# A change to a kernel

A Trainium2 kernel in raw Bass. Each change is traced through the code before it is run; then its result is given, and at the end why.

## The inputs

From the reference program:

~~~python
kernel_name = 'mk_macaron_d2_jaxref_r8_4b9b11'
~~~

The reference program's inputs, by name, type and shape:

~~~text
L0_attn_x: float32 [8, 512, 128]
L0_attn_ln1_g: float32 [128]
L0_attn_ln1_b: float32 [128]
L0_attn_ln2_g: float32 [128]
L0_attn_ln2_b: float32 [128]
L0_attn_Wq: float32 [128, 128]
L0_attn_bq: float32 [128]
L0_attn_Wk: float32 [128, 128]
L0_attn_bk: float32 [128]
L0_attn_Wv: float32 [128, 128]
L0_attn_bv: float32 [128]
L0_attn_Wi: float32 [128, 1]
L0_attn_bi: float32 [1]
L0_attn_Wf: float32 [128, 1]
L0_attn_bf: float32 [1]
L0_attn_Wo: float32 [128, 128]
L0_attn_bo: float32 [128]
L0_attn_W1: float32 [128, 384]
L0_attn_b1: float32 [384]
L0_attn_W2: float32 [384, 128]
L0_attn_b2: float32 [128]
L0_ffn_norm_w: float32 [128]
L0_ffn_w1: float32 [512, 128]
L0_ffn_w3: float32 [512, 128]
L0_ffn_w2: float32 [128, 512]
L0_ffn_gate_w: float32 [8, 128]
L0_ffn_a1: float32 [8, 16, 128]
L0_ffn_b1: float32 [8, 512, 16]
L0_ffn_a3: float32 [8, 16, 128]
L0_ffn_b3: float32 [8, 512, 16]
L0_ffn_a2: float32 [8, 16, 512]
L0_ffn_b2: float32 [8, 128, 16]
L1_attn_Wk: float32 [128, 128]
L1_attn_Wq: float32 [128, 128]
L1_attn_Wv: float32 [128, 128]
L1_attn_Wa: float32 [128, 128]
L1_attn_Wb: float32 [128, 128]
L1_ffn_centroids: float32 [8, 128]
L1_ffn_ln_g: float32 [8, 128]
L1_ffn_ln_b: float32 [8, 128]
L1_ffn_w1: float32 [8, 128, 512]
L1_ffn_b1: float32 [8, 512]
L1_ffn_w2: float32 [8, 512, 128]
L1_ffn_b2: float32 [8, 128]
~~~

## The kernel

This version passes the check below. Parts that the changes do not touch are left out, as marked.

~~~python
from contextlib import ExitStack
import numpy as np
import concourse.bass as bass
from concourse import mybir
F32 = mybir.dt.float32
F32R = mybir.dt.float32r
BF16 = mybir.dt.bfloat16
I32 = mybir.dt.int32
ALU = mybir.AluOpType
ACT = mybir.ActivationFunctionType
AX = mybir.AxisListType.X
P = 128
T = 4
S = P * T
NCH = 8
E = 8
R = 16
J = 4
JM = 3
EPS_LN, EPS_RMS, EPS_DEN = 1e-5, 1e-6, 1e-6
LORA, LEAK = 2.0, 0.01
REGION = NCH * S + P
NT = NCH * S // P + E
EXTRA = E * REGION
NROWS = EXTRA + E * P
STAGES = [("l0f", 0), ("l0a", 0), ("l0f", 1), ("l1f", 0), ("l1a", 0), ("l1f", 1)]
class Sem:
    def __init__(self, sem, per_chunk=1):
        self.sem, self.k = sem, per_chunk
# ... lines 30 to 33 left out
    def __init__(self, c, p, q, count, unit, call, stage):
        self.c, self.p, self.g, self.h = c, p, c + count * call, q + count // unit * call
        self.gs, self.stage = c + count * stage, stage
def step(s, count, unit, lanes, call, stage, body, i=None):
    def item(s):
        if i is None:
            return Item(s, s % unit, s // unit, count, unit, call, stage) if 0 <= s < count else None
        return Item(unit * i + s, s % unit, i + s // unit, count, unit, call, stage)
    body(*[item(s - n) for n in range(lanes)])
def pipeline(eng, count, unit, lanes, call, stage, body, first=0, skip=0, early=()):
    args = (count, unit, lanes, call, stage, body)
    first = max(lanes, unit, first)
    rounds = (count - first) // unit
    for s in range(skip, first):
        step(s, *args)
    with eng.Fori(0, rounds) as i:
        for s in range(first, first + unit):
            step(s, *args, i)
    for s in range(first + unit * rounds, count + lanes - 1):
        for at, run in early:
            if at == s:
                run()
        step(s, *args)
def build(nc, d, out):
    with ExitStack() as ctx:
        def sb(name, shape, dt=F32):
            return ctx.enter_context(nc.sbuf_tensor(name, shape, dt))
        def sem(name, per_chunk=1):
            return Sem(ctx.enter_context(nc.semaphore(name)), per_chunk)
        def tok(ap):
            return ap.rearrange("p (t d) -> p t d", t=T)
        bank = [ctx.enter_context(nc.psum_tensor(f"bank{i}", [P, S], F32)) for i in range(8)]
        x = sb("x", [P, NCH * T, P])
        ident = sb("ident", [P, P]); ident_bf = sb("ident_bf", [P, P], BF16)
# ... lines 68 to 80 left out
        cen = sb("cen", [P, E]); lng = sb("lng", [P, E]); lnb = sb("lnb", [P, E])
        stats = sb("stats", [P, T, 6]); part = sb("part", [P, 4, T]); mv = [sb(f"mv{i}", [P, T, 2]) for i in range(2)]
        sc = [sb(f"sc{i}", [P, 4, T]) for i in range(2)]
        yn = [sb(f"yn{i}", [P, T, P]) for i in range(2)]
        ys = [sb(f"ys{i}", [P, T, P]) for i in range(2)]
        tT = [sb(f"tT{i}", [P, S]) for i in range(2)]
        lg = sb("lg", [P, T, E]); lg2 = sb("lg2", [P, T, E]); gt = sb("gt", [P, T, E]); pr = sb("pr", [P, T, E])
# ... lines 88 to 102 left out
        z, h2, h2T = sb("z", [P, T, P]), sb("h2", [P, T, P]), gab[1][0]
        mpre, mlk, msq, moT = mT[0] + mT[1][:1], wT[0] + wT[1][:1], ua + ud[:1], oT
        stats2 = sb("stats2", [P, T, 6]); mv2 = sb("mv2", [P, T, 2]); part2 = sb("part2", [P, 4, T]); sc2 = sb("sc2", [P, 2, T])
        lower = sb("lower", [P, P]); ones = sb("ones", [P, P]); zrow = sb("zrow", [P, P])
        region = sb("region", [P, E]); one8 = sb("one8", [P, E]); tile_i = sb("tile_i", [P, NT], I32)
        tile_no = sb("tile_no", [P, NT])
        xnT = tT
        oh1 = [sb(f"oh1{i}", [P, T, E]) for i in range(2)]
        inv = [sb(f"inv{i}", [P, T]) for i in range(2)]; invs = sb("invs", [P, T]); ala = sb("ala", [P, T]); alt = sb("alt", [P, T])
        alpha = sb("alpha", [P, NCH * T])
        nxt = sb("nxt", [P, E])
        pos = sb("pos", [P, T, E]); slot = sb("slot", [P, T]); slot_i = [sb(f"slot_i{i}", [P, T], I32) for i in range(4)]
        slots = sb("slots", [P, NCH * T]); oh_all = sb("oh_all", [P, NCH * T, E]); shift = sb("shift", [P, E])
        moved = sb("moved", [P, NCH * T, E]); offs = sb("offs", [P, NCH * T]); out_rows = sb("out_rows", [P, NCH * T], I32)
        cnt = sb("cnt", [P, E]); cnt_i = sb("cnt_i", [P, E], I32); nt_i = sb("nt_i", [P, E], I32); ntf = sb("ntf", [P, E])
        ends = sb("ends", [P, E]); jump = sb("jump", [P, E]); past = sb("past", [P, NT, E]); hop = sb("hop", [P, NT, E])
        tab = sb("tab", [P, 2, NT]); tab_e = sb("tab_e", [P, NT], I32); tab_row = sb("tab_row", [P, NT], I32)
        pad_i = sb("pad_i", [P, E], I32)
        eb2b = sb("eb2b", [P, E, P])
        xin = [sb(f"xin{i}", [P, P]) for i in range(4)]
        xlT = [sb(f"xlT{i}", [P, P]) for i in range(2)]
        hb, hbT = sil, [act_[0][0], act_[0][1]]
        ob = [sb(f"ob{i}", [P, P]) for i in range(4)]
        gslot = [sb(f"gslot{i}", [P, T], I32) for i in range(2)]
        got = [sb(f"got{i}", [P, T, P]) for i in range(2)]
        yn4 = yn + got
        rows_in = nc.dram_tensor("rows_in", [NROWS, P], F32, kind="Internal").ap()
        rows_out = nc.dram_tensor("rows_out", [NT * P, P], F32, kind="Internal").ap()
        yT, zT, pr_, pT = tT, mT[0], [act_[0][0], act_[0][1]], [act_[1][0], act_[1][1]]
        vu = [z, h2]
        mxr = sb("mxr", [P, 2]); nmx = sb("nmx", [P, 2]); rs = sb("rs", [P, 2]); rsi = sb("rsi", [P, T]); tick = sb("tick", [P, 1]); held = sb("held", [P, 3])
        with nc.sbuf_tensor("split", [P, 29 * S], F32R) as split:
# ... lines 135 to 142 left out
        whole = lambda *pairs: [(t[tuple([slice(None)] * len(d[n].shape))], d[n]) for n, t in pairs]
# ... lines 144 to 150 left out
                  (eb2b[:, :, :].rearrange("p e d -> p (e d)"), d["eb2"].to_broadcast([P, E * P]))]
        late_loads = whole(("e1", e1), ("e2", e2)) + [(eb1b[:, :, :].rearrange("p e f -> p (e f)"), d["eb1"].to_broadcast([P, E * J * P]))]
        late_loaded, ffn_loaded, weights_loaded, x0_loaded, x_loaded, x_stored = sem("late_loaded"), sem("ffn_loaded"), sem("weights_loaded"), sem("x0_loaded"), sem("x_loaded"), sem("x_stored")
        zeroed, constants = sem("zeroed"), sem("constants", 8 + 2 * E)
        prod_ready, prod_saved, scaled, spread, weight_high, weight_low = (
            sem("prod_ready"), sem("prod_saved"), sem("scaled"), sem("spread"), sem("weight_high"), sem("weight_low"))
        x_done, bn_done, stats_ready = sem("x_done"), sem("bn_done", 4), sem("stats_ready")
# ... lines 158 to 178 left out
        rank_ready, rank_read, row_steps, rows_ready = (
            sem("rank_ready"), sem("rank_read"), sem("row_steps", 3), sem("rows_ready"))
        scattered = [sem(f"scattered{i}", 16 * T) for i in range(4)]
        gslot_ready, gathered = sem("gslot_ready"), [sem(f"gathered{i}", 16 * T) for i in range(2)]
        arrived = sem("arrived")
        carried_s, carried_g = sem("carried_s"), sem("carried_g")
        routing_reset, inv_steps = sem("routing_reset"), sem("inv_steps", 2)
        ends_ready, tab_steps, tabs_ready, extra_zeroed, padded = sem("ends_ready"), sem("tab_steps", 12), sem("tabs_ready"), sem("extra_zeroed", 16), sem("padded", 16 * E)
        tile_in = [sem(f"tile_in{i}", 16) for i in range(4)]
        tile_T, xlT_saved, hid_ready, hb_ready, hbT_ready, hbT_saved, o_ready, ob_ready = (
            sem(n) for n in ("tile_T", "xlT_saved", "hid_ready", "hb_ready", "hbT_ready", "hbT_saved", "o_ready", "ob_ready"))
        tile_out = [sem(f"tile_out{i}", 16) for i in range(4)]
# ... lines 191 to 196 left out
        STEPS = [(0, 0), (1, 0), (0, 1), (1, 1), (2, 0), (3, 0), (2, 1), (3, 1)]
        LAST = [STEPS.index((j, 1)) + 1 for j in range(J)]
        BH1, BH3, BV, BOUT, BMISC = (0, 1), (2, 3), (4, 5), 6, 7
        zeros8 = zrow[:, :].unsqueeze(1).to_broadcast([P, E, P])
        SPLITS = [(a1s, a1, 1.0), (a3s, a3, 1.0), (w1s, w1, 1.0), (b1s, b1, LORA), (w3s, w3, 1.0), (b3s, b3, LORA)]
        CALLS = sum(kind == "l1f" for kind, _ in STAGES)
        AFTER = {n + 1 for n, (kind, _) in enumerate(STAGES) if kind == "l1f"}
        def expert_of(eng, tile):
            return eng.value_load(tab_e[0:1, bass.ds(tile.c, 1)], min_val=0, max_val=E - 1)
        LANES = {"l0f": 4, "l0a": 6, "l1f": 3, "l1a": 4}
        UNIT = {"l0f": 2, "l0a": 2, "l1f": 4, "l1a": 2}
        def steps_early(stage):
            if stage in (-1, len(STAGES) - 1) or STAGES[stage][0] == "l1f" or STAGES[stage + 1][0] == "l1a":
# ... lines 210 to 219 left out
        def window(eng, row, first, n, most):
            return nc.values_load_multi_w_load_instructions(row[0:1, bass.ds(first, n)], engines=(eng.engine,),
                                                            min_val=0, max_val=most)[1]
# ... lines 223 to 229 left out
        def before_stage(eng, stage):
            if stage in AFTER:
                eng.wait_ge(*ob_ready(NT * (STAGES[stage - 1][1] + 1), ago=1))
            else:
                eng.wait_ge(*x_done(NCH * stage, ago=1))
        def first_chunk(ch):
            return ch.stage == 0 and isinstance(ch.c, int) and ch.c == 0
        def xc(ch):
            return x[:, bass.ds(ch.c * T, T), :]
        def fl(ap):
            return ap.rearrange("p t d -> p (t d)")
        kept_pe, kept_act, kept_dve = [], [], []
        @block.sync
        def _(sp):
            xd = d["x"].rearrange("(n p) d -> p n d", p=P)
            sp.dma_start(x[:, 0:T, :], xd[:, 0:T, :]).then_inc(x0_loaded.sem, 16)
            for dst, src in ffn_loads:
                sp.dma_start(dst, src).then_inc(ffn_loaded.sem, 16)
            sp.dma_start(x[:, T:, :], xd[:, T:, :]).then_inc(x_loaded.sem, 16)
            for dst, src in loads:
                sp.dma_start(dst, src).then_inc(weights_loaded.sem, 16)
            sp.wait_ge(*constants(0))
            sp.dma_start(rows_in[EXTRA:, :].rearrange("(n p) d -> p n d", p=P), zeros8).then_inc(extra_zeroed.sem, 16)
            l0_stages = [n for n, (kind, _) in enumerate(STAGES) if kind == "l0f"]
            if l0_stages:
                sp.wait_ge(*x_done(NCH * l0_stages[-1] + NCH - 1))
            for dst, src in late_loads:
                sp.dma_start(dst, src).then_inc(late_loaded.sem, 16)
            for call in range(CALLS):
                sp.wait_ge(*ends_ready(call))
                for r in window(sp, pad_i, 0, E, EXTRA - P):
                    sp.dma_start(rows_in[bass.ds(r, P), :], zrow[:, :]).then_inc(padded.sem, 16)
                sp.wait_ge(*tabs_ready(call))
                sp.wait_ge(*padded(call))
                for i in range(4):
                    sp.wait_ge(*scattered[i](NCH // 4 * (call + 1), ago=1))
                if call == 0:
                    sp.wait_ge(*extra_zeroed(0))
                def load(t, b, r=None):
                    if r is None:
                        r = sp.value_load(tab_row[0:1, bass.ds(t, 1)], min_val=0, max_val=NROWS - P)
                    sp.dma_start(xin[b][:, :], rows_in[bass.ds(r, P), :]).then_inc(tile_in[b].sem, 16)
                def store(t, b):
                    sp.wait_ge(*ob_ready(t + NT * call))
                    sp.dma_start(rows_out[bass.ds(t * P, P), :], ob[b][:, :]).then_inc(tile_out[b].sem, 16)
                for b in range(4):
                    load(b, b)
                def step(t, b, r=None):
                    if not isinstance(t, int) or t + 4 < NT:
                        sp.wait_ge(*tile_T(t + NT * call))
                        load(t + 4, b, r)
                    if not isinstance(t, int) or t >= 3:
                        store(t - 3, (b + 1) % 4)
                for b in range(4):
                    step(b, b)
                with sp.Fori(0, NT // 4 - 2) as i:
                    starts = window(sp, tab_row, 4 * i + 8, 4, NROWS - P)
                    for b in range(4):
                        step(4 * i + (4 + b), b, starts[b])
                for t in range(NT - 4, NT + 3):
                    step(t, t % 4)
            o = out.rearrange("a s d -> (a s) d").rearrange("(n p) d -> p n d", p=P)
            with sp.Fori(0, NCH) as c:
                sp.wait_ge(*(arrived(c + NCH * (CALLS - 1)) if STAGES[-1][0] == "l1f" else x_done(c + NCH * (len(STAGES) - 1))))
                sp.dma_start(o[:, bass.ds(c * T, T), :], x[:, bass.ds(c * T, T), :]).then_inc(x_stored.sem, 16)
            sp.wait_ge(x_stored.sem, 16 * NCH)
        @block.tensor
        def _(pe):
# ... lines 298 to 478 left out
            def expert(n0, n1, n2, n3):
                e_n1, e_n3 = experts(pe, kept_pe, n0, n3, n1, n3)
                if n1 is not None:
                    p, e = n1.p % 2, e_n1
                    pe.wait_ge(*xlT_saved(n1.g))
                    pe.wait_ge(*hb_ready(n1.g, ago=2))
                    mm(bank[p][:, :], xlT[p][:, :], e1[:, bass.ds(e, 1), :].rearrange("p a f -> p (a f)"),
                       start=True, stop=True).then_inc(hid_ready.sem, 1)
                if n0 is not None:
                    pe.wait_ge(*tile_in[n0.p](n0.h))
                    pe.wait_ge(*xlT_saved(n0.g, ago=2))
                    tr(bank[4 + n0.p % 2][:, 0:P], xin[n0.p][:, :], ident[:, :]).then_inc(tile_T.sem, 1)
                if n2 is not None:
                    p = n2.p % 2
                    pe.wait_ge(*hb_ready(n2.g))
                    pe.wait_ge(*hbT_saved(n2.g, ago=2))
                    for j in range(J):
                        last = tr(bank[2 + p][:, j * P:(j + 1) * P], hb[p][:, j * P:(j + 1) * P], ident[:, :])
                    last.then_inc(hbT_ready.sem, 1)
                if n3 is not None:
                    p, e = n3.p % 2, e_n3
                    pe.wait_ge(*hbT_saved(n3.g))
                    pe.wait_ge(*ob_ready(n3.g, ago=2))
                    for j in range(J):
                        last = mm(bank[6 + p][:, 0:P], hbT[p][:, j * P:(j + 1) * P],
                                  e2[:, bass.ds(e, 1), j, :].rearrange("p a d -> p (a d)"), start=j == 0, stop=j == J - 1)
                    last.then_inc(o_ready.sem, 1)
            def l1_attn(nx, st, pre, main):
                def rows(n):
                    if main is None:
                        return
                    g, p = main.g, main.p
                    if n < T:
                        pe.wait_ge(*exp_done(g, n - 1))
                        mm(bank[n % 2][:, :], zT[p][:, n * P:(n + 1) * P], yT[p][:, :], start=True, stop=True
                           ).then_inc(sc_ready.sem, 1)
                    if 1 <= n <= T:
                        k = (n - 1) % 2
                        pe.wait_ge(*exp_done(g, n))
                        pe.wait_ge(*pT_saved(g, n - 2))
                        transpose4(2 + k, lambda t: pr_[k][:, t * P:(t + 1) * P]).then_inc(pT_ready.sem, 1)
                    if n >= 2:
                        k = n % 2
                        pe.wait_ge(*pT_saved(g, n - 1))
                        pe.wait_ge(*ao_done(g, n - 3))
                        for t in range(T):
                            last = mm(bank[4 + k][:, 0:P], pT[k][:, t * P:(t + 1) * P], vu[p][:, t, :],
                                      start=t == 0, stop=t == T - 1)
                        last.then_inc(ao_ready.sem, 1)
# ... lines 528 to 558 left out
        def _(act):
# ... lines 560 to 664 left out
            def expert(n0, n1, n2, n3):
                e_n0, = experts(act, kept_act, n0, n3, n0)
                if n0 is not None:
                    p, e = n0.p % 2, e_n0
                    act.wait_ge(*tile_T(n0.g))
                    act.wait_ge(*hid_ready(n0.g, ago=2))
                    af(xlT[p][:, :], bank[4 + p][:, 0:P], ACT.Identity, bias=lnb[:, bass.ds(e, 1)], scale=lng[:, bass.ds(e, 1)]
                       ).then_inc(xlT_saved.sem, 1)
                if n2 is not None:
                    p = n2.p % 2
                    act.wait_ge(*hbT_ready(n2.g))
                    act.wait_ge(*o_ready(n2.g, ago=2))
                    af(hbT[p][:, :], bank[2 + p][:, :], ACT.Relu).then_inc(hbT_saved.sem, 1)
            def l1_attn(nx, st, pre, main):
                def rows(n):
                    if main is None:
                        return
                    g = main.g
                    if n < T:
                        k = n % 2
                        act.wait_ge(*nmax_done(g, n + 1))
                        act.wait_ge(*pT_ready(g, n - 1))
                        act.wait_ge(*rsum_done(g, n - 1))
                        af(pr_[k][:, :], bank[k][:, :], ACT.Exp, bias=nmx[:, k:k + 1], accum_out=rs[:, k:k + 1]
                           ).then_inc(exp_done.sem, 1)
                    if 1 <= n <= T:
                        k = (n - 1) % 2
                        act.wait_ge(*pT_ready(g, n))
                        act.wait_ge(*ao_ready(g, n - 2))
                        af(pT[k][:, :], bank[2 + k][:, :], ACT.Copy).then_inc(pT_saved.sem, 1)
                rows(0)
                if pre is not None:
                    act.wait_ge(*transposed(pre.gs))
                    act.wait_ge(*ao_ready(pre.g, ago=2))
                    af(yT[pre.p][:, :], bank[7][:, :], ACT.Copy).then_inc(yT_saved.sem, 1)
                rows(1)
                rows(2)
                rows(3)
                if pre is not None:
                    act.wait_ge(*zT_ready(pre.g))
                    af(zT[pre.p][:, :], bank[7][:, :], ACT.Copy).then_inc(zT_saved.sem, 1)
                rows(4)
                if pre is not None:
                    act.wait_ge(*v_ready(pre.g))
                    af(fl(vu[pre.p]), bank[7][:, :], ACT.Copy).then_inc(v_saved.sem, 1)
# ... lines 710 to 718 left out
        def _(dve):
# ... lines 720 to 751 left out
            def normalise(pre, row, residual, free=None):
                if pre is None:
                    return
                p, yp = pre.p % 2, (yn4 if free else yn)[pre.p]
                dve.wait_ge(*scale_steps(pre.gs))
                dve.wait_ge(*transposed(pre.gs, ago=2))
                if free:
                    dve.wait_ge(*free)
                    v.tensor_tensor(invs[:, :], sc[p][:, 2, :], sc[p][:, 3, :], ALU.mult).then_inc(inv_steps.sem, 1)
                for on, dst, r in ((residual, ys[p], 1), (True, yp, row)):
                    for t in range(T * on):
                        last = v.tensor_scalar(dst[:, t, :], xc(pre)[:, t, :], mv[p][:, t, 0:1], sc[p][:, r, t:t + 1],
                                               ALU.subtract, ALU.mult)
                last.then_inc(normed.sem, 1)
                if free:
                    dve.wait_ge(*inv_steps(pre.g, 1))
                    v.tensor_tensor(inv[p][:, :], invs[:, :], sc[p][:, 1, :], ALU.mult).then_inc(inv_steps.sem, 1)
# ... lines 769 to 787 left out
                    def link(ins, n):
                        ins.then_inc(top2_steps.sem, 1)
                        dve.wait_ge(*top2_steps(g, n))
# ... lines 791 to 850 left out
            def l0_attn(st, pre, gat, nrm, up, dn):
# ... lines 852 to 896 left out
                if dn is not None:
                    dve.wait_ge(*mback_ready(dn.g))
                    dve.wait_ge(*z_added(dn.g))
                    v.tensor_tensor(xc(dn), tok(bank[4][:, :]), xc(dn), ALU.add).then_inc(x_done.sem, 1)
                statistics(st, EPS_LN)
            def route(st, pre, srt):
                normalise(pre, 3, True, scattered[pre.p](pre.h, ago=1) if pre is not None else None)
                if srt is not None:
                    g, p = srt.g, srt.p % 2
                    def link(ins, n):
                        ins.then_inc(top1_steps.sem, 1)
                        dve.wait_ge(*top1_steps(g, n))
# ... lines 909 to 924 left out
                if srt is not None:
# ... lines 926 to 930 left out
                    v.tensor_tensor(nxt[:, :], bank[5][:, T * E:T * E + E], nxt[:, :], ALU.add).then_inc(rank_read.sem, 1)
                    v.tensor_tensor(pos[:, :, :], pos[:, :, :], oh1[p][:, :, :], ALU.mult).then_inc(row_steps.sem, 1)
                    dve.wait_ge(*row_steps(g, 2))
                    v.tensor_reduce(slot[:, :], pos[:, :, :], AX, ALU.add).then_inc(row_steps.sem, 1)
                    dve.wait_ge(*row_steps(g, 3))
                    dve.wait_ge(*scattered[srt.p](srt.h, ago=1))
                    v.tensor_copy(slot_i[srt.p][:, :], slot[:, :]).then_inc(rows_ready.sem, 1)
                    v.tensor_copy(slots[:, bass.ds(srt.c * T, T)], slot[:, :])
                    v.tensor_copy(oh_all[:, bass.ds(srt.c * T, T), :], oh1[p][:, :, :])
                    dve.wait_ge(*alpha_tanh(g))
                    v.tensor_scalar(alpha[:, bass.ds(srt.c * T, T)], alt[:, :], 0.25, 0.25, ALU.mult, ALU.add
                                    ).then_inc(alpha_ready.sem, 1)
            def tables(call):
                def link(ins, n):
                    ins.then_inc(tab_steps.sem, 1)
                    dve.wait_ge(*tab_steps(call, n))
                dve.wait_ge(*alpha_ready(NCH * call + NCH - 1))
                v.tensor_copy(pad_i[:, :], nxt[:, :]).then_inc(ends_ready.sem, 1)
                link(v.tensor_tensor(cnt[:, :], nxt[:, :], region[:, :], ALU.subtract), 1)
# ... lines 950 to 957 left out
                v.tensor_reduce(tab[:, 0, :], past[:, :, :], AX, ALU.add)
                link(v.tensor_tensor(hop[:, :, :], past[:, :, :], over_e(jump[:, :]), ALU.mult), 7)
                link(v.tensor_reduce(tab[:, 1, :], hop[:, :, :], AX, ALU.add), 8)
                link(v.tensor_tensor(shift[:, :], ends[:, :], ntf[:, :], ALU.subtract), 9)
                link(v.scalar_tensor_tensor(shift[:, :], shift[:, :], float(P), region[:, :], ALU.mult, ALU.subtract), 10)
                link(v.tensor_tensor(moved[:, :, :], oh_all[:, :, :], over_e(shift[:, :], NCH * T), ALU.mult), 11)
                link(v.tensor_reduce(offs[:, :], moved[:, :, :], AX, ALU.add), 12)
                v.tensor_tensor(out_rows[:, :], slots[:, :], offs[:, :], ALU.add)
                v.tensor_scalar(tab_e[:, :], tab[:, 0, :], float(E - 1), None, ALU.min)
                v.scalar_tensor_tensor(tab_row[:, :], tile_no[:, :], float(P), tab[:, 1, :], ALU.mult, ALU.add
                                       ).then_inc(tabs_ready.sem, 1)
            def expert(n0, n1, n2, n3):
                e_n1, e_n3 = experts(dve, kept_dve, n0, n3, n1, n3)
                if n1 is not None:
                    p, e = n1.p % 2, e_n1
                    dve.wait_ge(*hid_ready(n1.g))
                    dve.wait_ge(*hbT_ready(n1.g, ago=2))
                    v.tensor_tensor(hb[p][:, :], bank[p][:, :], eb1b[:, bass.ds(e, 1), :].rearrange("p a f -> p (a f)"), ALU.add
                                    ).then_inc(hb_ready.sem, 1)
                if n3 is not None:
                    p, e = n3.p % 2, e_n3
                    dve.wait_ge(*o_ready(n3.g))
                    dve.wait_ge(*tile_out[n3.p](n3.h, ago=1))
                    v.tensor_tensor(ob[n3.p][:, :], bank[6 + p][:, 0:P], eb2b[:, bass.ds(e, 1), :].rearrange("p a d -> p (a d)"), ALU.add
                                    ).then_inc(ob_ready.sem, 1)
            def fetch(nx):
                if nx is None:
                    return
                dve.wait_ge(*gathered[nx.p](nx.h, ago=1))
                v.tensor_copy(gslot[nx.p][:, :], out_rows[:, bass.ds(nx.c * T, T)]).then_inc(gslot_ready.sem, 1)
            def arrive(ch):
                if ch is None:
                    return
                dve.wait_ge(*gathered[ch.p](ch.h))
                for t in range(T):
                    xt = xc(ch)[:, t, :]
                    last = v.scalar_tensor_tensor(xt, got[ch.p][:, t, :], alpha[:, bass.ds(ch.c * T + t, 1)], xt,
                                                  ALU.mult, ALU.add)
                last.then_inc(arrived.sem, 1)
                dve.wait_ge(*arrived(ch.g))
            def l1_attn(nx, st, pre, main):
                def rows(n):
                    if main is None:
                        return
                    g = main.g
                    if n < T:
                        k = slice(n % 2, n % 2 + 1)
                        dve.wait_ge(*sc_ready(g, n + 1))
                        dve.wait_ge(*exp_done(g, n - 1))
                        v.tensor_reduce(mxr[:, k], bank[n % 2][:, :], AX, ALU.max).then_inc(max_done.sem, 1)
                        dve.wait_ge(*max_done(g, n + 1))
                        v.tensor_scalar(nmx[:, k], mxr[:, k], -1.0, None, ALU.mult).then_inc(nmax_done.sem, 1)
                    if 1 <= n <= T:
                        k = slice((n - 1) % 2, (n - 1) % 2 + 1)
                        dve.wait_ge(*exp_done(g, n))
                        v.reciprocal(rsi[:, n - 1:n], rs[:, k]).then_inc(rsum_done.sem, 1)
                    if n >= 2:
                        dve.wait_ge(*rsum_done(g, n - 1))
                        dve.wait_ge(*ao_ready(g, n - 1))
                        xi = xc(main)[:, n - 2, :]
                        v.scalar_tensor_tensor(xi, bank[4 + n % 2][:, 0:P], rsi[:, n - 2:n - 1], xi, ALU.mult, ALU.add
                                               ).then_inc(ao_done.sem, 1)
                rows(0)
                normalise(pre, 1, False)
                fetch(nx)
                rows(1)
                rows(2)
                rows(3)
# ... lines 1026 to 1034 left out
            for stage, (kind, call) in enumerate(STAGES):
# ... lines 1036 to 1039 left out
                if kind == "l1f":
                    tables(call)
                    dve.wait_ge(*tabs_ready(call))
                    dve.wait_ge(late_loaded.sem, 16 * len(late_loads))
                    pipeline(dve, NT, 4, 4, call, stage, expert, first=5)
            if STAGES[-1][0] == "l1f":
                def last_chunks(nx, ch):
                    fetch(nx)
                    arrive(ch)
                pipeline(dve, NCH, 2, 2, CALLS - 1, stage, last_chunks)
        @block.gpsimd
        def _(pool):
            pool.memset(ident[:, :], 0.0).then_inc(zeroed.sem, 1)
            pool.wait_ge(zeroed.sem, 1)
            pool.affine_select(out=ident[:, :], in_=ident[:, :], compare_op=ALU.not_equal, fill=1.0, base=0,
                               pattern=[[-1, P]], channel_multiplier=1).then_inc(constants.sem, 1)
            pool.memset(neghalf[:, :], -0.5).then_inc(constants.sem, 1)
            pool.wait_ge(constants.sem, 1)
            pool.tensor_copy(ident_bf[:, :], ident[:, :]).then_inc(constants.sem, 1)
            for e in range(E):
                pool.memset(pri[:, :, e:e + 1], float(E - e)).then_inc(constants.sem, 1)
            for e in range(E):
                pool.memset(region[:, e:e + 1], float(e * REGION)).then_inc(constants.sem, 1)
            pool.memset(one8[:, :], 1.0).then_inc(constants.sem, 1)
            pool.memset(zrow[:, :], 0.0).then_inc(constants.sem, 1)
            pool.memset(ones[:, :], 1.0).then_inc(constants.sem, 1)
            pool.memset(lower[:, :], 1.0).then_inc(zeroed.sem, 1)
            pool.wait_ge(zeroed.sem, 2)
            pool.affine_select(out=lower[:, :], in_=lower[:, :], compare_op=ALU.is_gt, fill=0.0, base=0,
                               pattern=[[1, P]], channel_multiplier=-1).then_inc(constants.sem, 1)
            pool.iota(tile_i[:, :], pattern=[[1, NT]], base=0, channel_multiplier=0).then_inc(zeroed.sem, 1)
            pool.wait_ge(zeroed.sem, 3)
            pool.tensor_copy(tile_no[:, :], tile_i[:, :]).then_inc(constants.sem, 1)
            pool.wait_ge(*constants(0))
            def scales(st, rows=(1, 3)):
                if st is None:
                    return
                pool.wait_ge(*stats_ready(st.gs))
                pool.wait_ge(*normed(st.gs, ago=2))
                for r in rows:
                    pool.tensor_tensor(sc[st.p % 2][:, r, :], sc[st.p % 2][:, r - 1, :], neghalf[:, :], ALU.pow
                                       ).then_inc(scale_steps.sem, 2 // len(rows))
            def l0_ffn(st, pre, main, tail):
                def total(j):
# ... lines 1084 to 1135 left out
            def carry_wait(ready, g, done, n):
                pool.wait_ge(*done(g, ago=1))
                pool.wait_ge(*ready(g))
                pool.tensor_tensor(out=held[:, n:n + 1], in0=one8[:, 0:1], in1=one8[:, 0:1], op=ALU.mult).then_inc(done.sem, 1)
            def route(st, pre, srt):
                scales(st)
                if srt is not None:
                    carry_wait(rows_ready, srt.g, carried_s, 1)
                    for t in range(T):
                        pool.indirect_dma_start(rows_in[:, :], bass.IndirectOffsetOnAxis(slot_i[srt.p][:, t:t + 1], 0),
                                                yn4[srt.p][:, t, :], None).then_inc(scattered[srt.p].sem, 16)
            def gather(nx):
                if nx is None:
                    return
                carry_wait(gslot_ready, nx.g, carried_g, 2)
                for t in range(T):
                    pool.indirect_dma_start(got[nx.p][:, t, :], None, rows_out[:, :],
                                            bass.IndirectOffsetOnAxis(gslot[nx.p][:, t:t + 1], 0)).then_inc(gathered[nx.p].sem, 16)
            def l1_attn(nx, st, pre, main):
                gather(nx)
                scales(st, rows=(1,))
            for stage, (kind, call) in enumerate(STAGES):
                run_stage(pool, stage, {"l0f": l0_ffn, "l0a": l0_attn, "l1f": route, "l1a": l1_attn})
                if kind == "l1f":
                    for b in range(4):
                        pool.wait_ge(*tile_out[b](NT // 4 * (call + 1), ago=1))
            if STAGES[-1][0] == "l1f":
                pipeline(pool, NCH, 2, 2, CALLS - 1, stage, lambda nx, ch: gather(nx))
def kernel(**inputs):
    import concourse.bacc as bacc
    from concourse.bass_utils import run_bass_kernel_spmd as run
    i = {n: np.asarray(a) for n, a in inputs.items()}
    f, a, m, t = "L0_ffn_", "L0_attn_", "L1_ffn_", "L1_attn_"
    D = P
# ... lines 1170 to 1191 left out
    d = {n: nc.dram_tensor(n + "_dram", w.shape, mybir.dt.from_np(w.dtype), kind="ExternalInput").ap() for n, w in lay.items()}
    out = nc.dram_tensor("out", i["L0_attn_x"].shape, F32, kind="ExternalOutput").ap()
# ... lines 1194 to 1197 left out
~~~

## The check

Each version is built for the chip and then run in the instruction-level simulator with its race detector on. The run must end, and the outputs must be finite and agree with the reference within bounds. A version can fail by a data race, a semaphore race, a deadlock, NaN or inf, wrong values, a read of memory that it has not written, or a refusal by the build. The simulator fills memory that was never written with NaN and refuses most reads of bytes that still belong to an earlier tile. The race detector takes semaphore waits and drains, with what follows from them, as order. Queue order serves between TensorE's matmuls and transposes, except in the row-tile case below; on another engine it does not order a compute instruction's write after an earlier compute instruction's read, whatever the distance. It also counts as data races, when nothing orders them, two engines on one PSUM bank and 32-partition quadrant, reads included; two matmuls from different row tiles of one tiling mode into one bank and quadrant; and two Pool instructions in which different Q7 cores both read or both write the same 16 partitions, the cores being counted from each operand's start partition. A wait on an engine's compute instruction covers its earlier compute instructions. Most reads of SBUF or PSUM bytes last written under another tensor's name are refused, padding included.

## Change 1, to the kernel above

~~~diff
--- before.py
+++ after.py
@@ -23,6 +23,7 @@
 NT = NCH * S // P + E
 EXTRA = E * REGION
 NROWS = EXTRA + E * P
+W = P + 1
 STAGES = [("l0f", 0), ("l0a", 0), ("l0f", 1), ("l1f", 0), ("l1a", 0), ("l1f", 1)]
 class Sem:
     def __init__(self, sem, per_chunk=1):
@@ -81,7 +82,9 @@
         cen = sb("cen", [P, E]); lng = sb("lng", [P, E]); lnb = sb("lnb", [P, E])
         stats = sb("stats", [P, T, 6]); part = sb("part", [P, 4, T]); mv = [sb(f"mv{i}", [P, T, 2]) for i in range(2)]
         sc = [sb(f"sc{i}", [P, 4, T]) for i in range(2)]
-        yn = [sb(f"yn{i}", [P, T, P]) for i in range(2)]
+        yw = [sb(f"yw{i}", [P, T, W]) for i in range(4)]
+        yn4 = [w[:, :, 0:P] for w in yw]
+        yn = yn4[:2]
         ys = [sb(f"ys{i}", [P, T, P]) for i in range(2)]
         tT = [sb(f"tT{i}", [P, S]) for i in range(2)]
         lg = sb("lg", [P, T, E]); lg2 = sb("lg2", [P, T, E]); gt = sb("gt", [P, T, E]); pr = sb("pr", [P, T, E])
@@ -103,7 +106,7 @@
         z, h2, h2T = sb("z", [P, T, P]), sb("h2", [P, T, P]), gab[1][0]
         mpre, mlk, msq, moT = mT[0] + mT[1][:1], wT[0] + wT[1][:1], ua + ud[:1], oT
         stats2 = sb("stats2", [P, T, 6]); mv2 = sb("mv2", [P, T, 2]); part2 = sb("part2", [P, 4, T]); sc2 = sb("sc2", [P, 2, T])
-        lower = sb("lower", [P, P]); ones = sb("ones", [P, P]); zrow = sb("zrow", [P, P])
+        lower = sb("lower", [P, P]); ones = sb("ones", [P, P]); zrow = sb("zrow", [P, 2 * E, W]); token_i = sb("token_i", [P, NCH * T + 2 * E], I32); token = sb("token", [P, NCH * T + 2 * E])
         region = sb("region", [P, E]); one8 = sb("one8", [P, E]); tile_i = sb("tile_i", [P, NT], I32)
         tile_no = sb("tile_no", [P, NT])
         xnT = tT
@@ -112,22 +115,19 @@
         alpha = sb("alpha", [P, NCH * T])
         nxt = sb("nxt", [P, E])
         pos = sb("pos", [P, T, E]); slot = sb("slot", [P, T]); slot_i = [sb(f"slot_i{i}", [P, T], I32) for i in range(4)]
-        slots = sb("slots", [P, NCH * T]); oh_all = sb("oh_all", [P, NCH * T, E]); shift = sb("shift", [P, E])
-        moved = sb("moved", [P, NCH * T, E]); offs = sb("offs", [P, NCH * T]); out_rows = sb("out_rows", [P, NCH * T], I32)
         cnt = sb("cnt", [P, E]); cnt_i = sb("cnt_i", [P, E], I32); nt_i = sb("nt_i", [P, E], I32); ntf = sb("ntf", [P, E])
         ends = sb("ends", [P, E]); jump = sb("jump", [P, E]); past = sb("past", [P, NT, E]); hop = sb("hop", [P, NT, E])
         tab = sb("tab", [P, 2, NT]); tab_e = sb("tab_e", [P, NT], I32); tab_row = sb("tab_row", [P, NT], I32)
         pad_i = sb("pad_i", [P, E], I32)
         eb2b = sb("eb2b", [P, E, P])
-        xin = [sb(f"xin{i}", [P, P]) for i in range(4)]
+        xin = [sb(f"xin{i}", [P, W]) for i in range(4)]
         xlT = [sb(f"xlT{i}", [P, P]) for i in range(2)]
         hb, hbT = sil, [act_[0][0], act_[0][1]]
         ob = [sb(f"ob{i}", [P, P]) for i in range(4)]
-        gslot = [sb(f"gslot{i}", [P, T], I32) for i in range(2)]
-        got = [sb(f"got{i}", [P, T, P]) for i in range(2)]
-        yn4 = yn + got
-        rows_in = nc.dram_tensor("rows_in", [NROWS, P], F32, kind="Internal").ap()
-        rows_out = nc.dram_tensor("rows_out", [NT * P, P], F32, kind="Internal").ap()
+        ids = [sb(f"ids{i}", [P, 1], I32) for i in range(4)]
+        got = [yn4[2], yn4[3]]
+        rows_in = nc.dram_tensor("rows_in", [NROWS, W], F32, kind="Internal").ap()
+        rows_out = nc.dram_tensor("rows_out", [NCH * S + 2 * E * P, P], F32, kind="Internal").ap()
         yT, zT, pr_, pT = tT, mT[0], [act_[0][0], act_[0][1]], [act_[1][0], act_[1][1]]
         vu = [z, h2]
         mxr = sb("mxr", [P, 2]); nmx = sb("nmx", [P, 2]); rs = sb("rs", [P, 2]); rsi = sb("rsi", [P, T]); tick = sb("tick", [P, 1]); held = sb("held", [P, 3])
@@ -151,7 +151,7 @@
                   (eb2b[:, :, :].rearrange("p e d -> p (e d)"), d["eb2"].to_broadcast([P, E * P]))]
         late_loads = whole(("e1", e1), ("e2", e2)) + [(eb1b[:, :, :].rearrange("p e f -> p (e f)"), d["eb1"].to_broadcast([P, E * J * P]))]
         late_loaded, ffn_loaded, weights_loaded, x0_loaded, x_loaded, x_stored = sem("late_loaded"), sem("ffn_loaded"), sem("weights_loaded"), sem("x0_loaded"), sem("x_loaded"), sem("x_stored")
-        zeroed, constants = sem("zeroed"), sem("constants", 8 + 2 * E)
+        zeroed, constants = sem("zeroed"), sem("constants", 10 + 2 * E)
         prod_ready, prod_saved, scaled, spread, weight_high, weight_low = (
             sem("prod_ready"), sem("prod_saved"), sem("scaled"), sem("spread"), sem("weight_high"), sem("weight_low"))
         x_done, bn_done, stats_ready = sem("x_done"), sem("bn_done", 4), sem("stats_ready")
@@ -179,11 +179,12 @@
         rank_ready, rank_read, row_steps, rows_ready = (
             sem("rank_ready"), sem("rank_read"), sem("row_steps", 3), sem("rows_ready"))
         scattered = [sem(f"scattered{i}", 16 * T) for i in range(4)]
-        gslot_ready, gathered = sem("gslot_ready"), [sem(f"gathered{i}", 16 * T) for i in range(2)]
+        fetched = [sem(f"fetched{i}", 16) for i in range(2)]
         arrived = sem("arrived")
-        carried_s, carried_g = sem("carried_s"), sem("carried_g")
+        carried_s, carried_o, ids_ready = sem("carried_s"), sem("carried_o"), sem("ids_ready")
         routing_reset, inv_steps = sem("routing_reset"), sem("inv_steps", 2)
-        ends_ready, tab_steps, tabs_ready, extra_zeroed, padded = sem("ends_ready"), sem("tab_steps", 12), sem("tabs_ready"), sem("extra_zeroed", 16), sem("padded", 16 * E)
+        numbered = sem("numbered")
+        ends_ready, tab_steps, tabs_ready, extra_zeroed, padded = sem("ends_ready"), sem("tab_steps", 8), sem("tabs_ready"), sem("extra_zeroed", 16), sem("padded", 16 * E)
         tile_in = [sem(f"tile_in{i}", 16) for i in range(4)]
         tile_T, xlT_saved, hid_ready, hb_ready, hbT_ready, hbT_saved, o_ready, ob_ready = (
             sem(n) for n in ("tile_T", "xlT_saved", "hid_ready", "hb_ready", "hbT_ready", "hbT_saved", "o_ready", "ob_ready"))
@@ -197,13 +198,12 @@
         STEPS = [(0, 0), (1, 0), (0, 1), (1, 1), (2, 0), (3, 0), (2, 1), (3, 1)]
         LAST = [STEPS.index((j, 1)) + 1 for j in range(J)]
         BH1, BH3, BV, BOUT, BMISC = (0, 1), (2, 3), (4, 5), 6, 7
-        zeros8 = zrow[:, :].unsqueeze(1).to_broadcast([P, E, P])
         SPLITS = [(a1s, a1, 1.0), (a3s, a3, 1.0), (w1s, w1, 1.0), (b1s, b1, LORA), (w3s, w3, 1.0), (b3s, b3, LORA)]
         CALLS = sum(kind == "l1f" for kind, _ in STAGES)
         AFTER = {n + 1 for n, (kind, _) in enumerate(STAGES) if kind == "l1f"}
         def expert_of(eng, tile):
             return eng.value_load(tab_e[0:1, bass.ds(tile.c, 1)], min_val=0, max_val=E - 1)
-        LANES = {"l0f": 4, "l0a": 6, "l1f": 3, "l1a": 4}
+        LANES = {"l0f": 4, "l0a": 6, "l1f": 3, "l1a": 3}
         UNIT = {"l0f": 2, "l0a": 2, "l1f": 4, "l1a": 2}
         def steps_early(stage):
             if stage in (-1, len(STAGES) - 1) or STAGES[stage][0] == "l1f" or STAGES[stage + 1][0] == "l1a":
@@ -241,6 +241,7 @@
         kept_pe, kept_act, kept_dve = [], [], []
         @block.sync
         def _(sp):
+            o = out.rearrange("a s d -> (a s) d").rearrange("(n p) d -> p n d", p=P)
             xd = d["x"].rearrange("(n p) d -> p n d", p=P)
             sp.dma_start(x[:, 0:T, :], xd[:, 0:T, :]).then_inc(x0_loaded.sem, 16)
             for dst, src in ffn_loads:
@@ -249,7 +250,7 @@
             for dst, src in loads:
                 sp.dma_start(dst, src).then_inc(weights_loaded.sem, 16)
             sp.wait_ge(*constants(0))
-            sp.dma_start(rows_in[EXTRA:, :].rearrange("(n p) d -> p n d", p=P), zeros8).then_inc(extra_zeroed.sem, 16)
+            sp.dma_start(rows_in[EXTRA:, :].rearrange("(n p) d -> p n d", p=P), zrow[:, E:, :]).then_inc(extra_zeroed.sem, 16)
             l0_stages = [n for n, (kind, _) in enumerate(STAGES) if kind == "l0f"]
             if l0_stages:
                 sp.wait_ge(*x_done(NCH * l0_stages[-1] + NCH - 1))
@@ -257,8 +258,8 @@
                 sp.dma_start(dst, src).then_inc(late_loaded.sem, 16)
             for call in range(CALLS):
                 sp.wait_ge(*ends_ready(call))
-                for r in window(sp, pad_i, 0, E, EXTRA - P):
-                    sp.dma_start(rows_in[bass.ds(r, P), :], zrow[:, :]).then_inc(padded.sem, 16)
+                for e, r in enumerate(window(sp, pad_i, 0, E, EXTRA - P)):
+                    sp.dma_start(rows_in[bass.ds(r, P), :], zrow[:, e, :]).then_inc(padded.sem, 16)
                 sp.wait_ge(*tabs_ready(call))
                 sp.wait_ge(*padded(call))
                 for i in range(4):
@@ -269,29 +270,42 @@
                     if r is None:
                         r = sp.value_load(tab_row[0:1, bass.ds(t, 1)], min_val=0, max_val=NROWS - P)
                     sp.dma_start(xin[b][:, :], rows_in[bass.ds(r, P), :]).then_inc(tile_in[b].sem, 16)
-                def store(t, b):
-                    sp.wait_ge(*ob_ready(t + NT * call))
-                    sp.dma_start(rows_out[bass.ds(t * P, P), :], ob[b][:, :]).then_inc(tile_out[b].sem, 16)
                 for b in range(4):
                     load(b, b)
-                def step(t, b, r=None):
-                    if not isinstance(t, int) or t + 4 < NT:
-                        sp.wait_ge(*tile_T(t + NT * call))
-                        load(t + 4, b, r)
-                    if not isinstance(t, int) or t >= 3:
-                        store(t - 3, (b + 1) % 4)
+                def next_load(t, b, r=None):
+                    sp.wait_ge(*tile_T(t + NT * call))
+                    sp.wait_ge(*ids_ready(t + NT * call))
+                    load(t + 4, b, r)
                 for b in range(4):
-                    step(b, b)
+                    next_load(b, b)
                 with sp.Fori(0, NT // 4 - 2) as i:
                     starts = window(sp, tab_row, 4 * i + 8, 4, NROWS - P)
                     for b in range(4):
-                        step(4 * i + (4 + b), b, starts[b])
-                for t in range(NT - 4, NT + 3):
-                    step(t, t % 4)
-            o = out.rearrange("a s d -> (a s) d").rearrange("(n p) d -> p n d", p=P)
-            with sp.Fori(0, NCH) as c:
-                sp.wait_ge(*(arrived(c + NCH * (CALLS - 1)) if STAGES[-1][0] == "l1f" else x_done(c + NCH * (len(STAGES) - 1))))
-                sp.dma_start(o[:, bass.ds(c * T, T), :], x[:, bass.ds(c * T, T), :]).then_inc(x_stored.sem, 16)
+                        next_load(4 * i + (4 + b), b, starts[b])
+                for b in range(4):
+                    sp.wait_ge(*tile_out[b](NT // 4 * (call + 1), ago=1))
+                def fetch(c, p):
+                    sp.dma_start(got[p], rows_out[bass.ds(c * S, S), :].rearrange("(t p) d -> p t d", p=P)
+                                 ).then_inc(fetched[p].sem, 16)
+                def store(c):
+                    sp.dma_start(o[:, bass.ds(c * T, T), :], x[:, bass.ds(c * T, T), :]).then_inc(x_stored.sem, 16)
+                final = call == CALLS - 1 and STAGES[-1][0] == "l1f"
+                for p in range(2):
+                    fetch(p, p)
+                with sp.Fori(0, NCH // 2 - 1) as i:
+                    for p in range(2):
+                        sp.wait_ge(*arrived(2 * i + (p + NCH * call)))
+                        fetch(2 * i + (p + 2), p)
+                        if final:
+                            store(2 * i + p)
+                if final:
+                    for c in range(NCH - 2, NCH):
+                        sp.wait_ge(*arrived(c + NCH * call))
+                        store(c)
+            if STAGES[-1][0] != "l1f":
+                for c in range(NCH):
+                    sp.wait_ge(*x_done(c + NCH * (len(STAGES) - 1)))
+                    store(c)
             sp.wait_ge(x_stored.sem, 16 * NCH)
         @block.tensor
         def _(pe):
@@ -487,7 +501,7 @@
                 if n0 is not None:
                     pe.wait_ge(*tile_in[n0.p](n0.h))
                     pe.wait_ge(*xlT_saved(n0.g, ago=2))
-                    tr(bank[4 + n0.p % 2][:, 0:P], xin[n0.p][:, :], ident[:, :]).then_inc(tile_T.sem, 1)
+                    tr(bank[4 + n0.p % 2][:, 0:P], xin[n0.p][:, 0:P], ident[:, :]).then_inc(tile_T.sem, 1)
                 if n2 is not None:
                     p = n2.p % 2
                     pe.wait_ge(*hb_ready(n2.g))
@@ -503,7 +517,7 @@
                         last = mm(bank[6 + p][:, 0:P], hbT[p][:, j * P:(j + 1) * P],
                                   e2[:, bass.ds(e, 1), j, :].rearrange("p a d -> p (a d)"), start=j == 0, stop=j == J - 1)
                     last.then_inc(o_ready.sem, 1)
-            def l1_attn(nx, st, pre, main):
+            def l1_attn(st, pre, main):
                 def rows(n):
                     if main is None:
                         return
@@ -675,7 +689,7 @@
                     act.wait_ge(*hbT_ready(n2.g))
                     act.wait_ge(*o_ready(n2.g, ago=2))
                     af(hbT[p][:, :], bank[2 + p][:, :], ACT.Relu).then_inc(hbT_saved.sem, 1)
-            def l1_attn(nx, st, pre, main):
+            def l1_attn(st, pre, main):
                 def rows(n):
                     if main is None:
                         return
@@ -901,6 +915,8 @@
                 statistics(st, EPS_LN)
             def route(st, pre, srt):
                 normalise(pre, 3, True, scattered[pre.p](pre.h, ago=1) if pre is not None else None)
+                if pre is not None:
+                    v.tensor_copy(yw[pre.p][:, :, P:W], token[:, bass.ds(pre.c * T, T)].unsqueeze(2)).then_inc(numbered.sem, 1)
                 if srt is not None:
                     g, p = srt.g, srt.p % 2
                     def link(ins, n):
@@ -935,8 +951,6 @@
                     dve.wait_ge(*row_steps(g, 3))
                     dve.wait_ge(*scattered[srt.p](srt.h, ago=1))
                     v.tensor_copy(slot_i[srt.p][:, :], slot[:, :]).then_inc(rows_ready.sem, 1)
-                    v.tensor_copy(slots[:, bass.ds(srt.c * T, T)], slot[:, :])
-                    v.tensor_copy(oh_all[:, bass.ds(srt.c * T, T), :], oh1[p][:, :, :])
                     dve.wait_ge(*alpha_tanh(g))
                     v.tensor_scalar(alpha[:, bass.ds(srt.c * T, T)], alt[:, :], 0.25, 0.25, ALU.mult, ALU.add
                                     ).then_inc(alpha_ready.sem, 1)
@@ -958,17 +972,15 @@
                 v.tensor_reduce(tab[:, 0, :], past[:, :, :], AX, ALU.add)
                 link(v.tensor_tensor(hop[:, :, :], past[:, :, :], over_e(jump[:, :]), ALU.mult), 7)
                 link(v.tensor_reduce(tab[:, 1, :], hop[:, :, :], AX, ALU.add), 8)
-                link(v.tensor_tensor(shift[:, :], ends[:, :], ntf[:, :], ALU.subtract), 9)
-                link(v.scalar_tensor_tensor(shift[:, :], shift[:, :], float(P), region[:, :], ALU.mult, ALU.subtract), 10)
-                link(v.tensor_tensor(moved[:, :, :], oh_all[:, :, :], over_e(shift[:, :], NCH * T), ALU.mult), 11)
-                link(v.tensor_reduce(offs[:, :], moved[:, :, :], AX, ALU.add), 12)
-                v.tensor_tensor(out_rows[:, :], slots[:, :], offs[:, :], ALU.add)
                 v.tensor_scalar(tab_e[:, :], tab[:, 0, :], float(E - 1), None, ALU.min)
                 v.scalar_tensor_tensor(tab_row[:, :], tile_no[:, :], float(P), tab[:, 1, :], ALU.mult, ALU.add
                                        ).then_inc(tabs_ready.sem, 1)
             def expert(n0, n1, n2, n3):
                 e_n1, e_n3 = experts(dve, kept_dve, n0, n3, n1, n3)
                 if n1 is not None:
+                    dve.wait_ge(*tile_in[n1.p](n1.h))
+                    dve.wait_ge(*tile_out[n1.p](n1.h, ago=1))
+                    v.tensor_copy(ids[n1.p][:, :], xin[n1.p][:, P:W]).then_inc(ids_ready.sem, 1)
                     p, e = n1.p % 2, e_n1
                     dve.wait_ge(*hid_ready(n1.g))
                     dve.wait_ge(*hbT_ready(n1.g, ago=2))
@@ -980,22 +992,17 @@
                     dve.wait_ge(*tile_out[n3.p](n3.h, ago=1))
                     v.tensor_tensor(ob[n3.p][:, :], bank[6 + p][:, 0:P], eb2b[:, bass.ds(e, 1), :].rearrange("p a d -> p (a d)"), ALU.add
                                     ).then_inc(ob_ready.sem, 1)
-            def fetch(nx):
-                if nx is None:
-                    return
-                dve.wait_ge(*gathered[nx.p](nx.h, ago=1))
-                v.tensor_copy(gslot[nx.p][:, :], out_rows[:, bass.ds(nx.c * T, T)]).then_inc(gslot_ready.sem, 1)
             def arrive(ch):
                 if ch is None:
                     return
-                dve.wait_ge(*gathered[ch.p](ch.h))
+                dve.wait_ge(*fetched[ch.p](ch.h))
                 for t in range(T):
                     xt = xc(ch)[:, t, :]
                     last = v.scalar_tensor_tensor(xt, got[ch.p][:, t, :], alpha[:, bass.ds(ch.c * T + t, 1)], xt,
                                                   ALU.mult, ALU.add)
                 last.then_inc(arrived.sem, 1)
                 dve.wait_ge(*arrived(ch.g))
-            def l1_attn(nx, st, pre, main):
+            def l1_attn(st, pre, main):
                 def rows(n):
                     if main is None:
                         return
@@ -1019,7 +1026,6 @@
                                                ).then_inc(ao_done.sem, 1)
                 rows(0)
                 normalise(pre, 1, False)
-                fetch(nx)
                 rows(1)
                 rows(2)
                 rows(3)
@@ -1043,10 +1049,7 @@
                     dve.wait_ge(late_loaded.sem, 16 * len(late_loads))
                     pipeline(dve, NT, 4, 4, call, stage, expert, first=5)
             if STAGES[-1][0] == "l1f":
-                def last_chunks(nx, ch):
-                    fetch(nx)
-                    arrive(ch)
-                pipeline(dve, NCH, 2, 2, CALLS - 1, stage, last_chunks)
+                pipeline(dve, NCH, 2, 1, CALLS - 1, stage, arrive)
         @block.gpsimd
         def _(pool):
             pool.memset(ident[:, :], 0.0).then_inc(zeroed.sem, 1)
@@ -1061,7 +1064,7 @@
             for e in range(E):
                 pool.memset(region[:, e:e + 1], float(e * REGION)).then_inc(constants.sem, 1)
             pool.memset(one8[:, :], 1.0).then_inc(constants.sem, 1)
-            pool.memset(zrow[:, :], 0.0).then_inc(constants.sem, 1)
+            pool.memset(zrow[:, :, 0:P], 0.0).then_inc(constants.sem, 1)
             pool.memset(ones[:, :], 1.0).then_inc(constants.sem, 1)
             pool.memset(lower[:, :], 1.0).then_inc(zeroed.sem, 1)
             pool.wait_ge(zeroed.sem, 2)
@@ -1070,6 +1073,10 @@
             pool.iota(tile_i[:, :], pattern=[[1, NT]], base=0, channel_multiplier=0).then_inc(zeroed.sem, 1)
             pool.wait_ge(zeroed.sem, 3)
             pool.tensor_copy(tile_no[:, :], tile_i[:, :]).then_inc(constants.sem, 1)
+            pool.iota(token_i[:, :], pattern=[[P, NCH * T + 2 * E]], base=0, channel_multiplier=1).then_inc(zeroed.sem, 1)
+            pool.wait_ge(zeroed.sem, 4)
+            pool.tensor_copy(token[:, :], token_i[:, :]).then_inc(constants.sem, 1)
+            pool.tensor_copy(zrow[:, :, P:W], token_i[:, NCH * T:].unsqueeze(2)).then_inc(constants.sem, 1)
             pool.wait_ge(*constants(0))
             def scales(st, rows=(1, 3)):
                 if st is None:
@@ -1143,24 +1150,18 @@
                     carry_wait(rows_ready, srt.g, carried_s, 1)
                     for t in range(T):
                         pool.indirect_dma_start(rows_in[:, :], bass.IndirectOffsetOnAxis(slot_i[srt.p][:, t:t + 1], 0),
-                                                yn4[srt.p][:, t, :], None).then_inc(scattered[srt.p].sem, 16)
-            def gather(nx):
-                if nx is None:
-                    return
-                carry_wait(gslot_ready, nx.g, carried_g, 2)
-                for t in range(T):
-                    pool.indirect_dma_start(got[nx.p][:, t, :], None, rows_out[:, :],
-                                            bass.IndirectOffsetOnAxis(gslot[nx.p][:, t:t + 1], 0)).then_inc(gathered[nx.p].sem, 16)
-            def l1_attn(nx, st, pre, main):
-                gather(nx)
+                                                yw[srt.p][:, t, :], None).then_inc(scattered[srt.p].sem, 16)
+            def expert(n0, n1, n2, n3):
+                if n3 is not None:
+                    carry_wait(ob_ready, n3.g, carried_o, 2)
+                    pool.indirect_dma_start(rows_out[:, :], bass.IndirectOffsetOnAxis(ids[n3.p][:, 0:1], 0), ob[n3.p][:, :], None
+                                            ).then_inc(tile_out[n3.p].sem, 16)
+            def l1_attn(st, pre, main):
                 scales(st, rows=(1,))
             for stage, (kind, call) in enumerate(STAGES):
                 run_stage(pool, stage, {"l0f": l0_ffn, "l0a": l0_attn, "l1f": route, "l1a": l1_attn})
                 if kind == "l1f":
-                    for b in range(4):
-                        pool.wait_ge(*tile_out[b](NT // 4 * (call + 1), ago=1))
-            if STAGES[-1][0] == "l1f":
-                pipeline(pool, NCH, 2, 2, CALLS - 1, stage, lambda nx, ch: gather(nx))
+                    pipeline(pool, NT, 4, 4, call, stage, expert, first=5)
 def kernel(**inputs):
     import concourse.bacc as bacc
     from concourse.bass_utils import run_bass_kernel_spmd as run
~~~

### Trace

1. Hunks in order.
- `W = P + 1` = 129.
- `yn` and `got` become views of four `yw` tensors `[P, T, 129]`.
- `zrow` grows to `[P, 16, 129]`. `token_i` and `token` (`[P, 48]`) are new.
- `slots`, `oh_all`, `shift`, `moved`, `offs`, `out_rows` and `gslot` go. `xin` widens and `ids` (4 × `[P,1]` int32) is new.
- `rows_in` gets 129 columns and `rows_out` 4096 + 2048 rows.
- `constants` is 10 + 2E. `fetched`, `carried_o`, `ids_ready` and `numbered` are new. `tab_steps` is 8.
- `LANES["l1a"]` goes from 4 to 3, with `nx` dropped.
- SP loads tiles, then fetches contiguous chunks and stores the output.
- PE transposes `xin[:, 0:P]`.
- DVE writes token numbers, drops four table links, copies `ids`, and loses `fetch`.
- Pool builds token numbers and scatters each `ob` tile by `ids`. `gather` is gone.

2. Is the constants count right? `affine_select`, `neghalf` and `ident_bf` give 3, `pri` 8, `region` 8, `one8`/`zrow`/`ones` 3, `lower` 1, `tile_no` 1: 24. The new `token` and `zrow[:, :, P:W]` copies make 26 = 10 + 16. `zeroed` runs ident 1, lower 2, tile_i 3, token_i 4, and `pool.wait_ge(zeroed.sem, 4)` precedes both readers of `token_i`. The iota is 128·j + p. The memset covers columns 0:128 of `zrow` and the copy column 128, so every byte is written before SP's `constants(0)` wait. Each Pool operand starts at partition 0, so the cores stay on their own partitions.

3. Are the identifiers legal and unique? Token columns 0..31 give 0..4095. `zrow[:, e, :]` gives 128(32+e)+p, up to 5119. `zrow[:, E:, :]` gives 5120..6143. `rows_out` has 6144 rows, so the maximum fits. The Trainium skill's DMA page says that a destination index repeated within one indirect DMA loses writes. A partial tile of expert e holds distinct tokens plus up to 127 of its 128 distinct pad rows. The extra area has 8 blocks with separate numbers. At least 32 tiles are used, so at most 8 of 40 are spare. Different experts' pads use different blocks. The jump computation is partly left out but unchanged. Values below 2^24 are exact in fp32, so the int32 copy recovers them.

4. Are pads within bounds? The last possible start is 7·4224 + 4096 = 33664 = `EXTRA - P`. Stale rows from call 0 past `nxt[e]` are covered by 128 freshly padded rows in call 1. The extra rows are written once and never written again.

5. Is the number in the row before its scatter? Route's `normalise` waits `scattered[pre.p](pre.h, ago=1)`, then DVE copies `token` into column 128 of `yw[pre.p]`. That chunk's `rows_ready` comes from a later DVE instruction, and Pool waits on it in `carry_wait`. The wait covers earlier DVE work, so `numbered` needs no waiter. The column copy and the normalised writes touch disjoint bytes.

6. SP tile loop: loads 0..3, then `next_load` 0..3 issues 4..7. `Fori(0, 8)` with t = 4i+4+b issues 8 (i=0, b=0), 24 (i=4, b=0) and 39 (i=7, b=3). The window starts at 4i+8, matching t+4. Each reload of `xin[b]` waits `tile_T(t)` for PE and `ids_ready(t)` for DVE, closing both reads.

7. Can `ids` or `ob` be overwritten under a scatter? DVE at n1 waits `tile_out[n1.p](n1.h, ago=1)`. For tile 4, h=1, the wait needs 16, which is the scatter of tile 0. At n3 it waits likewise before `ob`. Pool waits `ob_ready(n3.g)`. The ids copy of the same tile is an earlier DVE instruction, so it is covered. Only one scatter per semaphore is in flight.

8. Does that wait close a cycle? DVE step 5 has n1=4 and needs scatter 0. Pool issues scatter 0 after `ob_ready(0)`, given by DVE at step 3. A middle step s needs tile s-5, whose `ob` was ready at step s-2. SP's loads need only PE's transpose and DVE's n1 copy, which waits on the tile already loaded. Tile 8's load needs ids 4, from step 5. No cycle forms. Pool's pipeline has first=5, rounds (40-5)//4 = 8, then tail steps 37..42, so n3 reaches 39.

9. `carry_wait(ob_ready, n3.g, carried_o, 2)`: g runs 0..79 and one increment is given per tile. `held` has column 2, and the wait on `carried_o(g, ago=1)` orders successive writes.

10. Is `rows_out` complete before `fetch`? SP waits all four `tile_out[b](10·(call+1), ago=1)`, that is 160 then 320. Row c·512+t·128+p is token 128(4c+t)+p, matching x's layout and `(t p) d -> p t d`. Call 1's scatters overwrite only after call 0's fetches are consumed through `arrived` and the later DVE work.

11. Do fetches collide with `yw[2]`/`yw[3]` use? SP waited all four `scattered` semaphores before loading tiles. Initial fetches are chunks 0 and 1; i=0..2 waits `arrived` of 0..5 and fetches 2..7. DVE waits `fetched[ch.p](ch.h)`, one DMA in flight per semaphore. `l1a` normalises into `yw[0]`/`yw[1]`. Route in call 1 writes `yw[2]` on DVE after `arrive`, which ends with a wait on `arrived(ch.g)`. How many route steps `steps_early` places in the l1a tail is left out. With one lane fewer both the arrive step and the stage end move one earlier.

12. Final call: stores 0..5 in the loop and 6, 7 after, so `x_stored` reaches 128. `pipeline(dve, NCH, 2, 1, ...)` runs steps 0, 1, then 3 rounds of two, with an empty tail: eight arrivals, with h offset 4 from call 1. For l1a at three lanes: first=3, two rounds cover 3..6, tail 7..9; main reaches 7.

13. `tables`: the last link is 8, equal to `sem("tab_steps", 8)`. The wait at link 8 also covers the earlier reduce into `tab[:, 0, :]`. The removed `slots` and `oh_all` copies had no other printed reader. The remaining `slot` read is covered by the next chunk's `row_steps` waits.

14. Operand legality: `xin` slices, `[P,4,1]` views and the `ids` cast are ordinary SBUF operands. The scatter is on Pool without a cast, and the fetch and store are HWDGE copies. `yn` views are strided (129), so a hidden merge of t and d would be refused, but printed uses slice one t. SBUF grows by about 5.7 KB (16928 added, 11200 removed, unpadded); the total cannot be formed.

15. Weighing: no printed line gives a fault. The riskiest new access is Pool's scatter reading `ids` and `ob`, closed by `dve.wait_ge(*tile_out[n1.p](n1.h, ago=1))` together with the `ob_ready` wait. The next is the reload of `xin`, closed by `ids_ready`. Residual risk lies in space and in the left-out lines that use `yn` and `LANES`. The forecast is a pass.

Verdict before the run: it passes the check (chance of passing: 77 in 100).

### Result

The version passed the check.

## Why change 1 passed

A near version failed with a data race:

~~~text
RaceCondition: Single-core race (core 0)
WRITE(rows_out) without proper synchronization with prior op WRITE(rows_out) that updates tile_out3 to 144, but this WRITE only waited on tile_out3 >= 128. Both are SDMA packets (numbered per (queue, engine) ring, over the whole run, in the order their producers registered them): prior is packet #67 on SWDGE queue 0 (qPoolDynamic) engine 15; current is packet #68 on SWDGE queue 0 (qPoolDynamic) engine 0: different SDMA engines of one queue, and nothing but a waited semaphore orders packets across engines. Remedy: wait the earlier DMA's semaphore before issuing the later one, or keep every pack [cut]
[cut]
~~~

From that version to this one (the hunks that bear on the fault; one other is left out):

~~~diff
--- before.py
+++ after.py
@@ -107,5 +107,5 @@
         mpre, mlk, msq, moT = mT[0] + mT[1][:1], wT[0] + wT[1][:1], ua + ud[:1], oT
         stats2 = sb("stats2", [P, T, 6]); mv2 = sb("mv2", [P, T, 2]); part2 = sb("part2", [P, 4, T]); sc2 = sb("sc2", [P, 2, T])
-        lower = sb("lower", [P, P]); ones = sb("ones", [P, P]); zrow = sb("zrow", [P, W]); token_i = sb("token_i", [P, NCH * T + 1], I32); token = sb("token", [P, NCH * T + 1])
+        lower = sb("lower", [P, P]); ones = sb("ones", [P, P]); zrow = sb("zrow", [P, 2 * E, W]); token_i = sb("token_i", [P, NCH * T + 2 * E], I32); token = sb("token", [P, NCH * T + 2 * E])
         region = sb("region", [P, E]); one8 = sb("one8", [P, E]); tile_i = sb("tile_i", [P, NT], I32)
         tile_no = sb("tile_no", [P, NT])
@@ -128,5 +128,5 @@
         got = [yn4[2], yn4[3]]
         rows_in = nc.dram_tensor("rows_in", [NROWS, W], F32, kind="Internal").ap()
-        rows_out = nc.dram_tensor("rows_out", [NCH * S + P, P], F32, kind="Internal").ap()
+        rows_out = nc.dram_tensor("rows_out", [NCH * S + 2 * E * P, P], F32, kind="Internal").ap()
         yT, zT, pr_, pT = tT, mT[0], [act_[0][0], act_[0][1]], [act_[1][0], act_[1][1]]
         vu = [z, h2]
@@ -199,5 +199,4 @@
         LAST = [STEPS.index((j, 1)) + 1 for j in range(J)]
         BH1, BH3, BV, BOUT, BMISC = (0, 1), (2, 3), (4, 5), 6, 7
-        zeros8 = zrow[:, :].unsqueeze(1).to_broadcast([P, E, W])
         SPLITS = [(a1s, a1, 1.0), (a3s, a3, 1.0), (w1s, w1, 1.0), (b1s, b1, LORA), (w3s, w3, 1.0), (b3s, b3, LORA)]
         CALLS = sum(kind == "l1f" for kind, _ in STAGES)
@@ -252,5 +251,5 @@
                 sp.dma_start(dst, src).then_inc(weights_loaded.sem, 16)
             sp.wait_ge(*constants(0))
-            sp.dma_start(rows_in[EXTRA:, :].rearrange("(n p) d -> p n d", p=P), zeros8).then_inc(extra_zeroed.sem, 16)
+            sp.dma_start(rows_in[EXTRA:, :].rearrange("(n p) d -> p n d", p=P), zrow[:, E:, :]).then_inc(extra_zeroed.sem, 16)
             l0_stages = [n for n, (kind, _) in enumerate(STAGES) if kind == "l0f"]
             if l0_stages:
@@ -260,6 +259,6 @@
             for call in range(CALLS):
                 sp.wait_ge(*ends_ready(call))
-                for r in window(sp, pad_i, 0, E, EXTRA - P):
-                    sp.dma_start(rows_in[bass.ds(r, P), :], zrow[:, :]).then_inc(padded.sem, 16)
+                for e, r in enumerate(window(sp, pad_i, 0, E, EXTRA - P)):
+                    sp.dma_start(rows_in[bass.ds(r, P), :], zrow[:, e, :]).then_inc(padded.sem, 16)
                 sp.wait_ge(*tabs_ready(call))
                 sp.wait_ge(*padded(call))
@@ -1075,8 +1074,8 @@
             pool.wait_ge(zeroed.sem, 3)
             pool.tensor_copy(tile_no[:, :], tile_i[:, :]).then_inc(constants.sem, 1)
-            pool.iota(token_i[:, :], pattern=[[P, NCH * T + 1]], base=0, channel_multiplier=1).then_inc(zeroed.sem, 1)
+            pool.iota(token_i[:, :], pattern=[[P, NCH * T + 2 * E]], base=0, channel_multiplier=1).then_inc(zeroed.sem, 1)
             pool.wait_ge(zeroed.sem, 4)
             pool.tensor_copy(token[:, :], token_i[:, :]).then_inc(constants.sem, 1)
-            pool.tensor_copy(zrow[:, P:W], token_i[:, NCH * T:NCH * T + 1]).then_inc(constants.sem, 1)
+            pool.tensor_copy(zrow[:, :, P:W], token_i[:, NCH * T:].unsqueeze(2)).then_inc(constants.sem, 1)
             pool.wait_ge(*constants(0))
             def scales(st, rows=(1, 3)):
~~~

The delicate place is Pool's scatter of each expert tile into `rows_out`. Four `tile_out` semaphores let scatters of different tiles be in flight together, and `dve.wait_ge(*tile_out[n1.p](n1.h, ago=1))` orders a tile's `ids` copy behind the scatter four tiles earlier. DVE runs that wait for tile n+2 just before it gives `ob_ready` for tile n, so through `ob_ready` the scatter of tile n comes after that of tile n-2 while n1 runs, but never after that of tile n-1. Neighbouring tiles must therefore never name the same row.

Here the rows are disjoint. Tokens own 0..4095. `zrow[:, e, :]` gives each expert's padding its own block within 4096..5119. `zrow[:, E:, :]` gives the spare tiles eight blocks in 5120..6143. An expert has at most one partial tile, and at most 40 - 32 = 8 tiles are spare. That each spare tile takes its own block rests partly on left-out table lines.

In the near version every padding and spare row came from one `[P, W]` `zrow`, numbered 4096..4223. Two tiles with filler rows then wrote the same rows. The message's 144 = 9 × 16 on `tile_out3` is the scatter of tile 35 in call 0. The later writer knew only 128, which is tile 31; it is likely tile 36, though the message does not name it.

The deciding rule is in the message and in the Trainium skill's DMA page: nothing but a waited semaphore orders packets across engines.

The trace in hindsight. The forecast was right. Step 3 decided it: "Different experts' pads use different blocks", with separate numbers for the eight spare blocks. It cites the rule on duplicates within one DMA, while the near version's message concerns two DMAs; the disjoint blocks answer both.

Step 15 ranks the reuse of `ids` and `ob` as the riskiest access, but the wait it names does not order adjacent tiles' scatters.

Step 3 rested partly on left-out jump lines, step 11 on `steps_early` and `run_stage`, and step 14 on an SBUF total that could not be formed. The pass settles those doubts for this build and simulator run. A chip was not run.

To carry over. When contiguous stores become indirect scatters kept in flight on several semaphores, check that filler rows as well as real rows have distinct destinations across all scatters that can overlap, not just within one DMA.
